# A change to a kernel

A Trainium2 kernel in raw Bass. Each change is traced through the code before it is run; then its result is given, and at the end why.

## The inputs

From the reference program:

~~~python
kernel_name = 'mk_cond_seq_d4_seqx_r4_8f9d6b'
~~~

The reference program's inputs, by name, type and shape:

~~~text
x: float32 [4, 512, 288]
cond_1152: float32 [4, 288]
L0_cond_P: float32 [288, 64]
L0_cond_W: float32 [2016, 288]
L0_cond_b: float32 [2016]
L1_cond_W_qkv: float32 [288, 864]
L1_cond_b_qkv: float32 [864]
L1_cond_W_proj: float32 [288, 288]
L1_cond_b_proj: float32 [288]
L1_cond_W_fc1: float32 [288, 1152]
L1_cond_b_fc1: float32 [1152]
L1_cond_W_fc2: float32 [1152, 288]
L1_cond_b_fc2: float32 [288]
L1_cond_W_ada: float32 [288, 1728]
L1_cond_b_ada: float32 [1728]
L2_cond_w_adaln: float32 [288, 1728]
L2_cond_b_adaln: float32 [1728]
L2_cond_w_qkv: float32 [288, 864]
L2_cond_b_qkv: float32 [864]
L2_cond_w_proj: float32 [288, 288]
L2_cond_b_proj: float32 [288]
L2_cond_w_gate: float32 [288, 4]
L2_cond_w1: float32 [4, 288, 1152]
L2_cond_b1: float32 [4, 1152]
L2_cond_w2: float32 [4, 1152, 288]
L2_cond_b2: float32 [4, 288]
L3_cond_qkv_w: float32 [288, 864]
L3_cond_qkv_b: float32 [864]
L3_cond_out_w: float32 [288, 288]
L3_cond_out_b: float32 [288]
L3_cond_w1: float32 [288, 1152]
L3_cond_b1: float32 [1152]
L3_cond_w2: float32 [1152, 288]
L3_cond_b2: float32 [288]
L3_cond_ada_w: float32 [288, 1728]
L3_cond_ada_b: float32 [1728]
~~~

## The kernel

This version passes the check below. Parts that the changes do not touch are left out, as marked.

~~~python
from contextlib import ExitStack
import concourse.bass as bass
from concourse import mybir
F32 = mybir.dt.float32
F16 = mybir.dt.float16
BF16 = mybir.dt.bfloat16
ALU = mybir.AluOpType
ACT = mybir.ActivationFunctionType
AX_X = mybir.AxisListType.X
# ... lines 10 to 15 stand in the diff
TAYLOR = 13
H, D = 16, 18
NL = 3
# ... lines 19 to 24 stand in the diff
def free_at_start(eng, *sems):
    for sem in sems:
        eng.sem_inc(sem, FREE)
class Order:
    def __init__(self, eng, sem, start=0):
        self.eng, self.sem, self.n = eng, sem, start
    def __call__(self, ins):
        self.n = self.n + 1
        ins.then_inc(self.sem, 1)
# ... lines 34 to 74 stand in the diff
        def sb(name, shape, dt=F32):
            return ctx.enter_context(nc.sbuf_tensor(name, shape, dt))
# ... lines 77 to 126 left out
        eyeB = sb("eye_batches", [D0, 2, B, D0])
# ... lines 128 to 133 stand in the diff
        n2g, alpha, absa = sb("norm2_guarded", [KC, 1]), sb("alpha", [KC, 1]), sb("alpha_abs", [KC, 1])
        zT = sb("z_transposed", [D0, NTOK])
        bank = [ctx.enter_context(nc.psum_tensor(f"bank{i}", [128, 512], F32)) for i in range(8)]
        psq, psr = bank[0], bank[1]
        s_p, s_x, s_c, s_w, s_b = sem("p_in"), sem("x_in"), sem("cond_in"), sem("skew_w_in"), sem("skew_b_in")
        s_ad, s_adb = sem("ada_w_in"), sem("ada_b_in")
        s_clear, s_mask = sem("masks_cleared"), sem("masks_ready")
        s_dve, s_whi, s_wlo = sem("dve_order"), sem("weights_high"), sem("weights_split")
# ... lines 142 to 146 left out
        s_abs, s_hp, s_h = sem("abs_ready"), sem("horner_product"), sem("horner_ready")
# ... lines 148 to 152 left out
        s_mp, s_mr, s_tp, s_md = sem("mod_products"), sem("mod_rows_ready"), sem("mods_transposed"), sem("mods_ready")
# ... lines 154 to 157 left out
        NG, NA = 4, 4
        GW, AW = NSKEW // NG, 6 * C // NA
# ... lines 160 to 166 stand in the diff
            sp.dma_start(cT[:], io["condT"]).then_inc(s_c, 16)
            sp.dma_start(Wsk[:], io["skewT"].rearrange("(c p) n -> p c n", p=KC)).then_inc(s_w, 16)
            sp.dma_start(skb[:], io["skew_b"].partition_broadcast(B)).then_inc(s_b, 16)
            sp.dma_start(Wad[:], io["ada_w0"].rearrange("(c p) n -> p c n", p=KC)).then_inc(s_ad, 16)
            sp.dma_start(bad[:], io["ada_b0"].partition_broadcast(B)).then_inc(s_adb, 16)
            for b in range(B):
                sp.dma_start(X[:, b * NT:(b + 1) * NT, :],
                             io["x"][b].rearrange("(t p) c -> p t c", p=128)).then_inc(s_x, 16)
# ... lines 175 to 181 left out
                off += n
# ... lines 183 to 189 stand in the diff
        @block.gpsimd
        def _(pool):
            free_at_start(pool, s_kept)
            for m, v in ((ident, 0.0), (from_row, 1.0), (eye3, 0.0), (upper, 1.0), (Up, 0.0), (lower, 1.0), (eyeB, 0.0),
# ... lines 194 to 226 left out
        def _(pe):
# ... lines 228 to 235 left out
            def step(k):
# ... lines 237 to 240 left out
                pe.matmul(psr[0:KC, 0:D0], ek[:, 0:1].to_broadcast([KC, KC]), Aw[:, 0, 0:D0],
                          start=True, stop=True).then_inc(s_prod, 1)
            def mods_of(l, k):
# ... lines 244 to 260 stand in the diff
            with pe.Fori(0, WAIT_SKEW) as n:
# ... lines 262 to 361 left out
        def _(dve):
# ... lines 363 to 381 left out
            STEP = 14
            def step(link, k):
# ... lines 384 to 416 left out
                dve.wait_ge(s_dve, link.n)
                dve.tensor_tensor(am[:].unsqueeze(2), Aw[:, :, nxt], from_row[:, :, nxt], ALU.mult).then_inc(s_col, 1)
            def mods_of(l, k, start):
# ... lines 420 to 422 left out
                with dve.Fori(0, MODS) as g:
                    step(Order(dve, s_dve, g * STEP + start), g + k)
# ... lines 425 to 435 stand in the diff
            k, start = 0, link.n
# ... lines 437 to 541 left out
            with dve.Fori(0, B) as b:
# ... lines 543 to 545 left out
                for t in range(NT):
                    xt = X[:, one(b * NT + t), :].squeeze(1)
                    dve.wait_ge(s_dp, FREE + b * NT + t + 1)
                    dve.tensor_tensor(xt, xt, bank[t][:, 0:C], ALU.add).then_inc(s_d, 1)
HD_ROWS = [6 * D, 5 * D, 5 * D]
QK_OFF = [0, 6 * D, 11 * D]
NPARTS = NK * (2 * NK + 1)
NTRI = 6
# ... lines 554 to 560 stand in the diff
    @property
# ... lines 562 to 566 left out
def attention_half(nc, io, T, l):
    X, ident, mods = T["x"], T["ident"], T["mods"]
    with nc.cleanup_on_exit(), ExitStack() as ctx:
        def sb(name, shape, dt=F32):
            return ctx.enter_context(nc.sbuf_tensor(f"a{l}_{name}", shape, dt))
# ... lines 572 to 575 left out
        W = T["w_att"]
        qkb = sb("qk_bias", [6 * D, 2, NK])
        bv = sb("v_bias", [128, C])
        bp = sb("proj_bias", [128, C])
        st6 = sb("ln_stats", [128, NT, 6])
# ... lines 581 to 590 stand in the diff
        QS = sb("q_stack", [128, 2, H, NTOK], BF16)
        KS = sb("k_stack", [128, 2, H, NTOK], BF16)
        MX = sb("minus_max", [128, 2, 16])
        MT = sb("minus_max_T", [16, 2, 128], BF16)
# ... lines 595 to 602 stand in the diff
        mx_banks = [ps(f"mx{i}") for i in range(2)]
        dd_banks = [ps(f"dd{i}") for i in range(2)]
        av = [ps(f"av{i}") for i in range(2)]
        s_small, s_w, s_set = sem("biases_in"), sem("w1_split"), sem("constants_set")
        s_dve, s_var, s_rstd, s_xn = sem("dve_order"), sem("var_ready"), sem("rstd_ready"), sem("xn_ready")
        s_h, s_part, s_V, s_go = sem("h_ready"), sem("qk_parts_ready"), sem("v_ready"), sem("waits_taken")
        s_stk = [sem(f"stack{i}_loaded") for i in range(NTRI)]
        s_st, s_str = sem("st_written"), sem("st_read")
        s_mm, s_mmr = sem("mx_written"), sem("mx_read")
        s_dd, s_ddr = sem("dd_written"), sem("dd_read")
        s_mt, s_md, s_av, s_oT = sem("max_T_ready"), sem("max_row_loaded"), sem("av_unit_done"), sem("o_T_ready")
        s_hi = sem("w1_high")
        s_g, s_O, s_oh = sem("gate_picked"), sem("o_tokens_ready"), sem("o_parts_ready")
# ... lines 616 to 622 left out
        def _(sp):
# ... lines 624 to 627 left out
            def stacks(i):
# ... lines 629 to 631 left out
                for s in range(NTRI):
                    n = min(3, H - 3 * s)
                    for side, S in ((1, KS), (0, QS)):
                        for r, pq in enumerate(PRODUCTS):
                            sp.dma_start(S[r * D:(r + 1) * D, one(i % 2), 3 * s:3 * s + n, :].squeeze(1),
                                         PT3[s * D:(s + 1) * D, side, 0:n, pq[side], :]).then_inc(s_stk[s], 16)
            sp.wait_ge(s_set, 3)
            stacks(0)
# ... lines 640 to 649 stand in the diff
                pool.wait_ge(s_var, i + 1)
                pool.tensor_tensor(rstd[:], ve[:], T["minus_half"][:], ALU.pow).then_inc(s_rstd, 1)
# ... lines 652 to 676 left out
            pool.wait_ge(s_md, 16 * 4 * B)
        @block.scalar
        def _(act):
            free_at_start(act, s_oT, s_str)
            def qkv(i, st):
                act.wait_ge(s_small, 48)
                for n, c in enumerate((0, 2)):
# ... lines 684 to 691 stand in the diff
                    M = HD_ROWS[c]
                    act.wait_ge(s_st, st.n + 1)
                    if n < 2:
                        act.wait_ge(s_h, NK * i + 1 + 2 * n)
                    else:
                        act.wait_ge(s_part, 6 * i + n - 1)
                    act.activation(v32[0:M, n % 2, :], st.bank[0:M, :], ACT.Identity, bias=qkb[0:M, side, c:c + 1],
                                   scale=1.0 / WS).then_inc(s_str, 1)
# ... lines 700 to 722 left out
            attend(B - 1, st)
# ... lines 724 to 741 stand in the diff
                pe.wait_ge(s_h, NK * (i + 1))
# ... lines 743 to 755 stand in the diff
                pe.wait_ge(s_mmr, FREE + mm.n - 1)
                for g in range(4):
                    tr = pe.transpose(mm.bank[:, g * 128:(g + 1) * 128], oT[:, g, t * 128:(t + 1) * 128], ident[:])
                tr.then_inc(s_mm, 1)
                mm.k += 1
            def by_channel(i, t, mm):
# ... lines 762 to 774 stand in the diff
                    pe.wait_ge(s_stk[h // 3], 16 * 12 * (i + 1))
                pe.wait_ge(s_mmr, FREE + mm.n - 1)
                pe.matmul(mm.bank[:], QS[0:KS_ROWS, one(i % 2), h, t * 128:(t + 1) * 128].squeeze(1),
                          KS[0:KS_ROWS, one(i % 2), h, :].squeeze(1), start=True, stop=True).then_inc(s_mm, 1)
# ... lines 779 to 859 left out
            between(B - 1, None, st, mm, dd)
# ... lines 861 to 869 stand in the diff
                dve.sem_inc(s_go, 1)
                for t in range(NT):
                    dve.bn_aggr(mv[:, t, :], st6[:, t, :]).then_inc(s_dve, 1)
                link.pass_by(NT)
                dve.wait_ge(s_dve, link.n)
                dve.tensor_scalar_add(ve[:], mv[:, :, 1:2].squeeze(2), EPS).then_inc(s_var, 1)
# ... lines 876 to 897 stand in the diff
                src = v32[0:M, n % 2, :]
                P = lambda p: PT3[0:M, side, c, p, :]
                dve.wait_ge(s_str, FREE + st.n + 1)
# ... lines 901 to 904 left out
                dve.tensor_tensor(P(2), rest[0:M, :], P(1), ALU.subtract).then_inc(s_part, 1)
# ... lines 906 to 924 left out
            def attend(link, i, mm, dd, last, new=None):
# ... lines 926 to 928 left out
                for U in range(16):
# ... lines 930 to 934 left out
                    for hd in range(4):
                        if hm < H or not last:
                            take_max(i + hm // H, hm % H, hd, mm)
                        if hd == 2 and (hm - 1) % 4 == 3 and (hm - 1 < H or not last):
                            maxima_row(i, (hm - 1) // 4, dd)
            def values_and_gate(i):
                if not first(i):
# ... lines 942 to 966 stand in the diff
                dd.k += 1
                link(dve.tensor_tensor(y, y, gbc[:], ALU.mult))
                xt = X[:, one(i * NT + t), :].squeeze(1)
                link(dve.tensor_tensor(xt, xt, y, ALU.add))
# ... lines 971 to 1002 left out
                    maxima_row(0, 0, dd)
# ... lines 1004 to 1010 stand in the diff
                dd = Uses(dd_banks, TURN_DD * i, BEFORE_DD)
# ... lines 1012 to 1022 left out
def one(n):
# ... lines 1024 to 1029 stand in the diff
    routed = len(passes) > 1
    with nc.cleanup_on_exit(), ExitStack() as ctx:
        def sb(name, shape, dt=F32):
            return ctx.enter_context(nc.sbuf_tensor(f"m{l}_{name}", shape, dt))
        def ps(name):
# ... lines 1035 to 1041 stand in the diff
        b1 = sb("b1", [128, len(passes), NF])
        b2 = sb("b2_rows", [128, len(passes), C])
        st6 = sb("ln_stats", [128, NT, 6])
# ... lines 1045 to 1060 stand in the diff
        sel = sb("selected", [128, NT, NE])
        tot = sb("half_total", [128, NT])
        arg = sb("sigmoid_arg", [128, NT, NE])
        cw = sb("expert_weight", [128, B * NT, NE])
        hb = [ps(f"hidden{i}") for i in range(3)]
        ob = [ps(f"out{t}") for t in range(NT)]
        DD = ps("dd")
        s_small, s_raw2, s_w1, s_w2 = sem("biases_in"), sem("w2_raw_in"), sem("w1_split"), sem("w2_split")
        s_dve, s_var, s_rstd, s_xn, s_h = (sem("dve_order"), sem("var_ready"), sem("rstd_ready"),
                                                   sem("xn_ready"), sem("h_ready"))
        s_dd, s_ddev, s_g, s_th, s_arg, s_cw = (sem("dd_written"), sem("dd_read"), sem("gate_picked"), sem("tanh_ready"),
                                                sem("arg_ready"), sem("weights_ready"))
        s_hb, s_gelu, s_hs, s_out, s_ob, s_x = (sem("hidden_written"), sem("gelu_done"), sem("hidden_split"), sem("out_added"),
                                                sem("out_read"), sem("x_updated"))
        s_hi, s_wlo = sem("weights_high"), sem("attention_weights_split")
        s_wgs, s_clr, s_go = sem("router_w_split"), sem("cleared"), sem("waits_taken")
# ... lines 1077 to 1079 left out
        base_raw = T["raw_count"]
        @block.sync
        def _(sp):
            for n, m in enumerate(passes):
# ... lines 1084 to 1106 stand in the diff
                pool.memset(cmp[:], 0.0).then_inc(s_clr, 1)
            def rsqrt(i):
                pool.wait_ge(s_var, i + 1)
                pool.tensor_tensor(rstd[:], ve[:], T["minus_half"][:], ALU.pow).then_inc(s_rstd, 1)
            rsqrt(0)
            pool.wait_ge(T["s_raw"], base_raw)
            split_w2(pool, raw1, W2[0], s_hi, 0, s_w2)
            for i in range(1, B):
                rsqrt(i)
            done = NF
# ... lines 1117 to 1134 stand in the diff
                    act.wait_ge(s_hb, k + f + 1)
                    act.wait_ge(s_hs, FREE + k + max(0, f - 1))
                    act.activation(g32[:, f % 2, :], hb[f % 3][:], ACT.Gelu_apprx_tanh, bias=b1[:, n, f:f + 1],
                                   scale=1.0 / WS).then_inc(s_gelu, 1)
                act.wait_ge(s_out, FREE + k + NF)
                act.wait_ge(s_x, FREE + (n * B + i) * NT)
                for t in range(NT):
                    act.activation(y[:, t, :], ob[t][:, 0:C], ACT.Copy, scale=1.0 / WS).then_inc(s_ob, 1)
# ... lines 1143 to 1156 left out
        def _(pe):
# ... lines 1158 to 1167 stand in the diff
                pe.wait_ge(s_ddev, FREE + DDL * i + NK)
                for c in range(NK):
                    mm = pe.matmul(DD[:, c * KC:(c + 1) * KC], gcol[:, c:c + 1].to_broadcast([KC, 128]),
# ... lines 1171 to 1186 stand in the diff
                    chunk(i, step)
                elif step == NK:
                    gate(i)
                elif routed and step == NK + 1:
                    router(i)
            def mlp(n, i, ahead=None):
                k = (n * B + i) * NF
                pe.wait_ge(s_h, NK * (i + 1) if n == 0 else NK * B)
                def out(f):
                    if isinstance(i, int) and i == 0 and n == 0 or not isinstance(i, int):
                        pe.wait_ge(s_w2, NF * n + f + 1)
# ... lines 1198 to 1200 left out
                    for t in range(NT):
                        for q, (a, w) in enumerate(SPLITS):
                            mm = pe.matmul(ob[t][:, 0:C], Hs[:, a, f % 3, t * 128:(t + 1) * 128], W2[n % 2][:, w, f, :],
# ... lines 1204 to 1219 stand in the diff
                        layernorm(ahead, PE_STEPS.index(f))
                out(NF - 2)
                if ahead is not None and routed:
# ... lines 1223 to 1233 left out
        def _(dve):
            free_at_start(dve, s_hs, s_x, s_ddev)
            def layernorm(link, i, step):
                dd = DDL * i
                if step == 0:
                    for t in range(NT):
                        link(dve.bn_stats(st6[:, t, :], X[:, one(i * NT + t), :].squeeze(1)))
                    dve.sem_inc(s_go, 1)
                    for t in range(NT):
                        dve.bn_aggr(mv[:, t, :], st6[:, t, :]).then_inc(s_dve, 1)
# ... lines 1244 to 1264 stand in the diff
                    dve.tensor_copy(gbc[:, one(i), :].squeeze(1), DD[:, 0:C]).then_inc(s_ddev, 1)
                elif routed and step == 3 + NK:
                    router(link, i, dd)
            def router(link, i, dd):
                dve.wait_ge(s_dd, dd + NK + 2)
# ... lines 1270 to 1272 left out
                for e in range(NE):
                    for lo, hi, op in ((0, e, ALU.is_ge), (e + 1, NE, ALU.is_gt)):
                        if lo < hi:
                            last = dve.tensor_tensor(cmp[:, :, e, lo:hi], lg[:, :, lo:hi],
# ... lines 1277 to 1288 left out
            def mlp(link, n, i, ahead=None):
# ... lines 1290 to 1303 left out
                for t in range(NT):
# ... lines 1305 to 1309 left out
                    if routed:
                        link(dve.scalar_tensor_tensor(yt, yt, cw[:, one(i * NT + t), n:n + 1].squeeze(1), g, ALU.mult, ALU.mult))
                    else:
                        link(dve.tensor_tensor(yt, yt, g, ALU.mult))
# ... lines 1314 to 1326 stand in the diff
                expert_weights(link, 0)
            start, LN, MLP = link.n, 2 * NT + NK + (6 + 4 + 1 if routed else 0), NF + 2 * NT
# ... lines 1329 to 1338 left out
def tokens(i, t, n, per=NTOK):
    at0 = i * per + t * 128
    return slice(at0, at0 + n) if isinstance(i, int) else bass.ds(at0, n)
NL_RUN = NL
def build(nc, io, out):
    with ExitStack() as ctx:
        def sb(name, shape, dt=F32):
            return ctx.enter_context(nc.sbuf_tensor(name, shape, dt))
        T = {
# ... lines 1348 to 1359 stand in the diff
        for l in range(NL_RUN):
            attention_half(nc, io, T, l)
            mlp_half(nc, io, T, l)
        store(nc, T, out)
def store(nc, T, out):
    with ExitStack() as ctx:
        s_out = nc.alloc_semaphore("out_written")
# ... lines 1367 to 1405 left out
    io = {k: nc.dram_tensor(f"in_{k}", v.shape, mybir.dt.from_np(v.dtype), kind="ExternalInput").ap()
          for k, v in arrays.items()}
# ... lines 1408 to 1411 left out
~~~

## The check

Each version is built for the chip and then run in the instruction-level simulator with its race detector on. The run must end, and the outputs must be finite and agree with the reference within bounds. A version can fail by a data race, a semaphore race, a deadlock, NaN or inf, wrong values, a read of memory that it has not written, or a refusal by the build. The simulator fills memory that was never written with NaN and refuses most reads of bytes that still belong to an earlier tile. The race detector takes semaphore waits and drains, with what follows from them, as order. Queue order serves between TensorE's matmuls and transposes, except in the row-tile case below; on another engine it does not order a compute instruction's write after an earlier compute instruction's read, whatever the distance. It also counts as data races, when nothing orders them, two engines on one PSUM bank and 32-partition quadrant, reads included; two matmuls from different row tiles of one tiling mode into one bank and quadrant; and two Pool instructions in which different Q7 cores both read or both write the same 16 partitions, the cores being counted from each operand's start partition. A wait on an engine's compute instruction covers its earlier compute instructions. Most reads of SBUF or PSUM bytes last written under another tensor's name are refused, padding included.

## Change 1, to the kernel above

~~~diff
--- before.py
+++ after.py
@@ -10,6 +10,9 @@
 B, NTOK, C = 4, 512, 288
 NT = NTOK // 128
 NK, KC = 3, 96
+CR = C - 2 * 128
+KCH = [128, 128, 3 * CR]
+CX = C + 2 * CR
 D0 = 64
 NSKEW = D0 * (D0 - 1) // 2
 NSQ = 18
@@ -19,6 +22,7 @@
 FF = 4 * C
 NF = FF // 128
 NE = 4
+RAW_W1 = 64
 WS = 256.0
 EPS = 1e-6
 FREE = 1
@@ -34,41 +38,65 @@
         self.eng.wait_ge(self.sem, self.n)
     def pass_by(self, count):
         self.n = self.n + count
-def split(pool, hi, lo, src, s_hi, n, s_done):
+SPLITS = [(0, 0), (1, 0), (0, 1)]
+PASSES = [(c, a, w) for c in range(2) for a, w in SPLITS] + [(2, None, None)]
+def part_of(pair, c, part, cols):
+    return pair[0][:, part, c, cols] if c < 2 else pair[1][:, cols]
+def dense(pe, out, lhs, lhs_cols, rhs, rhs_cols, weights_left, sem):
+    for n, (c, a, w) in enumerate(PASSES):
+        l, r = (w, a) if weights_left else (a, w)
+        mm = pe.matmul(out, part_of(lhs, c, l, lhs_cols), part_of(rhs, c, r, rhs_cols), start=(n == 0),
+                       stop=(n == len(PASSES) - 1))
+    if sem is not None:
+        mm.then_inc(sem, 1)
+    return mm
+def split(pool, src, hi, lo, of, s_hi, n, s_done):
     pool.tensor_scalar(src, src, WS, 1.0, ALU.mult, ALU.mult).then_inc(s_hi, 1)
-    pool.wait_ge(s_hi, 2 * n + 1)
+    pool.wait_ge(s_hi, 3 * n + 1)
     pool.tensor_copy(hi, src).then_inc(s_hi, 1)
-    pool.wait_ge(s_hi, 2 * n + 2)
-    pool.tensor_tensor(lo, src, hi, ALU.subtract).then_inc(s_done, 1)
+    pool.wait_ge(s_hi, 3 * n + 2)
+    pool.tensor_tensor(lo, src[of], hi[of], ALU.subtract).then_inc(s_hi, 1)
+    pool.wait_ge(s_hi, 3 * n + 3)
+    pool.sem_inc(s_done, 1)
+ALL, LOW_W, LOW_H = slice(0, 128), slice(2 * CR, 3 * CR), slice(CR, 2 * CR)
+def load_rows(sp, to, src, sem):
+    sp.dma_start(to[:, 0:2, :], src[0:256].rearrange("(c p) n -> p c n", p=128)).then_inc(sem, 16)
+    for j in range(3):
+        sp.dma_start(to[j * CR:(j + 1) * CR, 2, :], src[256:C]).then_inc(sem, 16)
+def by_chunk(staging):
+    return staging[:].rearrange("p (c n) -> p c n", c=3)
 def load_w1(sp, io, to, m, sem):
-    sp.dma_start(to[0:KC, :].rearrange("p (c n) -> p c n", c=NK),
-                 io[f"w1_{m}"].rearrange("(c p) n -> p c n", p=KC)).then_inc(sem, 16)
+    load_rows(sp, by_chunk(to), io[f"w1_{m}"], sem)
 def load_w2(sp, io, to, m, sem):
     sp.dma_start(to[:, 0:NF * C].rearrange("p (f n) -> p f n", f=NF),
                  io[f"w2_{m}"].rearrange("(f p) n -> p f n", p=128)).then_inc(sem, 16)
 def load_attention_weights(sp, io, T, l):
-    v = T["staging"][0:KC, 0:NK * 4 * C].rearrange("p (c n) -> p c n", c=NK)
-    sp.dma_start(v[:, :, 0:3 * C], io[f"qkv_w{l}"].rearrange("(c p) n -> p c n", p=KC)).then_inc(T["s_raw"], 16)
-    sp.dma_start(v[:, :, 3 * C:4 * C], io[f"proj_w{l}"].rearrange("(c p) n -> p c n", p=KC)).then_inc(T["s_raw"], 16)
+    v = by_chunk(T["staging"])
+    load_rows(sp, v[:, :, 0:3 * C], io[f"qkv_w{l}"], T["s_raw"])
+    load_rows(sp, v[:, :, 3 * C:4 * C], io[f"proj_w{l}"], T["s_raw"])
 def split_w1(pool, raw, W1, s_hi, n, s_done):
-    view = raw[0:KC, :].rearrange("p (c n) -> p c n", c=NK)
-    split(pool, W1[:, 0, :, :], W1[:, 1, :, :], view, s_hi, n, s_done)
+    v = by_chunk(raw)
+    split(pool, v[:, 0:2, :], W1[0][:, 0, :, :], W1[0][:, 1, :, :], ALL, s_hi, n, s_done)
+    split(pool, v[0:KCH[2], 2, :], W1[1][:], W1[1][LOW_W, :], LOW_W, s_hi, n + 1, s_done)
 def split_w2(pool, raw, W2, s_hi, n, s_done):
     for f in range(NF):
-        split(pool, W2[:, 0, f, :], W2[:, 1, f, :], raw[:, f * C:(f + 1) * C], s_hi, n + f, s_done)
+        split(pool, raw[:, f * C:(f + 1) * C], W2[:, 0, f, :], W2[:, 1, f, :], ALL, s_hi, n + f, s_done)
 def split_attention_weights(pool, T, s_hi, n, s_done):
-    W = T["w_att"]
-    view = T["staging"][0:KC, 0:NK * 4 * C].rearrange("p (c n) -> p c n", c=NK)
-    for k in range(NK):
+    W, view = T["w_att"], by_chunk(T["staging"])
+    def columns(k, src, place):
+        nonlocal n
+        if k < 2:
+            split(pool, src, place(W[0][:, 0, k, :]), place(W[0][:, 1, k, :]), ALL, s_hi, n, s_done)
+        else:
+            split(pool, src, place(W[1][:]), place(W[1][LOW_W, :]), LOW_W, s_hi, n, s_done)
+        n += 1
+    for k in range(3):
         for side in range(2):
-            heads = view[:, k, side * C:(side + 1) * C].rearrange("p (h d) -> p h d", d=D)
+            heads = view[0:KCH[k], k, side * C:(side + 1) * C].rearrange("p (h d) -> p h d", d=D)
             for c in range(NK):
                 to = side * C + QK_OFF[c]
-                part = lambda p: W[:, p, k, to:to + HD_ROWS[c]].rearrange("p (h d) -> p h d", d=D)
-                split(pool, part(0), part(1), heads[:, c::NK, :], s_hi, n, s_done)
-                n += 1
-        split(pool, W[:, 0, k, 2 * C:], W[:, 1, k, 2 * C:], view[:, k, 2 * C:], s_hi, n, s_done)
-        n += 1
+                columns(k, heads[:, c::NK, :], lambda w: w[:, to:to + HD_ROWS[c]].rearrange("p (h d) -> p h d", d=D))
+        columns(k, view[0:KCH[k], k, 2 * C:], lambda w: w[:, 2 * C:])
 def prepare_and_rotate(nc, io, T):
     X, ident, mods = T["x"], T["ident"], T["mods"]
     with nc.cleanup_on_exit(), ExitStack() as ctx:
@@ -128,6 +156,7 @@
         Wad = sb("ada_weights", [KC, NK, 6 * C])
         bad = sb("ada_bias", [B, 6 * C])
         mrow = sb("mod_rows", [B, 6 * C])
+        mrep = sb("mod_rest_repeated", [B, 4, 3, CR])
         xs = sb("x_of_batch", [128, NT, C])
         xT = sb("x_transposed", [KC, NK, B * NTOK])
         inv = sb("inverse_of_step", [D0, TAYLOR])
@@ -160,7 +189,7 @@
         MODS, HORNER, SQUARES, XT = NA, TAYLOR - 1, NSQ, B
         WAIT_SKEW = 6
         REST = D0 - NL * MODS - WAIT_SKEW - HORNER - SQUARES - XT
-        IJ = [(v, c) for v in range(6) for c in range(NK)]
+        MR = NA + 2
         @block.sync
         def _(sp):
             sp.dma_start(Aw[:, :, 0:D0], io["P"].rearrange("(c p) d -> p c d", p=KC)).then_inc(s_p, 16)
@@ -183,7 +212,7 @@
             for l in range(NL):
                 if l + 1 < NL:
                     sp.wait_ge(s_mp, NA * (l + 1))
-                    sp.wait_ge(s_mr, FREE + NA * (l + 1))
+                    sp.wait_ge(s_mr, FREE + MR * (l + 1))
                     sp.dma_start(Wad[:], io[f"ada_w{l + 1}"].rearrange("(c p) n -> p c n", p=KC)).then_inc(s_ad, 16)
                     sp.dma_start(bad[:], io[f"ada_b{l + 1}"].partition_broadcast(B)).then_inc(s_adb, 16)
             load_attention_weights(sp, io, T, 0)
@@ -244,17 +273,23 @@
                 pe.wait_ge(s_ad, 16 * (l + 1))
                 with pe.Fori(0, MODS) as g:
                     step(g + k)
-                    pe.wait_ge(s_mr, FREE + g + NA * l)
+                    pe.wait_ge(s_mr, FREE + g + MR * l)
                     for c in range(NK):
                         mm = pe.matmul(bank[2][0:B, 0:AW], sT[:, c, :], Wad[:, c, bass.ds(g * AW, AW)],
                                        start=(c == 0), stop=(c == NK - 1))
                     mm.then_inc(s_mp, 1)
-                pe.wait_ge(s_mr, FREE + NA * (l + 1))
+                pe.wait_ge(s_mr, FREE + MR * (l + 1))
                 if l:
                     pe.wait_ge(s_md, l)
-                for n, (v, c) in enumerate(IJ):
-                    mm = pe.transpose(bank[6][0:KC, n * B:(n + 1) * B], mrow[:, v * C + c * KC:v * C + (c + 1) * KC],
-                                      ident[0:B, 0:B])
+                for n, v in enumerate((0, 1, 3, 4)):
+                    for c in range(3):
+                        rows = mrow[:, v * C + c * 128:v * C + (c + 1) * 128] if c < 2 else mrep[:, n, :, :].rearrange("b j r -> b (j r)")
+                        to = (3 * n + c) * B
+                        pe.transpose(bank[6][0:KCH[c], to:to + B], rows, ident[0:B, 0:B])
+                for n, v in enumerate((2, 5)):
+                    for c in range(NK):
+                        to = (3 * (4 + n) + c) * B
+                        mm = pe.transpose(bank[6][0:KC, to:to + B], mrow[:, v * C + c * KC:v * C + (c + 1) * KC], ident[0:B, 0:B])
                 mm.then_inc(s_tp, 1)
             pe.wait_ge(s_p, 16)
             pe.wait_ge(s_mask, 7)
@@ -425,11 +460,17 @@
                     dve.wait_ge(s_mp, g + (NA * l + 1))
                     dve.tensor_tensor(mrow[:, bass.ds(g * AW, AW)], bank[2][0:B, 0:AW], bad[:, bass.ds(g * AW, AW)],
                                       ALU.add).then_inc(s_mr, 1)
+                dve.wait_ge(s_mr, FREE + MR * l + NA)
+                m6 = mrow[:].rearrange("b (v n) -> b v n", n=C)
+                for half in range(2):
+                    dve.tensor_copy(mrep[:, 2 * half:2 * half + 2, :, :], m6[:, 3 * half:3 * half + 2, C - CR:C].unsqueeze(2)
+                                    .to_broadcast([B, 2, 3, CR])).then_inc(s_mr, 1)
                 dve.wait_ge(s_tp, l + 1)
-                src = bank[6][0:KC, 0:len(IJ) * B].rearrange("p (v c b) -> p v c b", v=6, c=NK)
-                for v in range(6):
-                    last = dve.tensor_scalar(mods[:, l, v, :, :], src[:, v, :, :], float(v % 3 == 1), None, ALU.add)
-                last.then_inc(s_md, 1)
+                src = bank[6][:, 0:18 * B].rearrange("p (v c b) -> p v c b", v=6, c=3)
+                for n in range(4):
+                    for c, rows in ((slice(0, 2), 128), (slice(2, 3), KCH[2])):
+                        dve.tensor_scalar(mods[0:rows, l, n, c, :], src[0:rows, n, c, :], float(n % 2), None, ALU.add)
+                dve.tensor_copy(T["gates"][:, l, :, :, :], src[0:KC, 4:6, :, :]).then_inc(s_md, 1)
             def steps_alone(count, k, start):
                 with dve.Fori(0, count) as n:
                     step(Order(dve, s_dve, n * STEP + start), n + k)
@@ -554,7 +595,6 @@
 PRODUCTS = [(0, 0), (0, 1), (0, 2), (1, 0), (1, 1), (2, 0)]
 KS_ROWS = len(PRODUCTS) * D
 LEAD = 6
-SPLITS = [(0, 0), (1, 0), (0, 1)]
 class Uses:
     def __init__(self, banks, turns=0, k=0):
         self.banks, self.turns, self.k = banks, turns, k
@@ -581,10 +621,10 @@
         mv = sb("ln_mean_var", [128, NT, 2])
         ve = sb("ln_var_eps", [128, NT])
         rstd = sb("ln_rstd", [128, NT])
-        xn = sb("normalized", [128, NT, C])
-        hT = sb("h_parts", [KC, 2, NK, NTOK], F16)
-        v32 = sb("h_or_qk32", [6 * D, 2, NTOK])
-        rest = sb("h_or_qk_rest", [6 * D, NTOK])
+        xn = sb("normalized", [128, NT, CX])
+        hT = (sb("h_parts", [128, 2, 2, NTOK], F16), sb("h_rest", [KCH[2], NTOK], F16))
+        v32 = sb("h_or_qk32", [128, 2, NTOK])
+        rest = sb("h_or_qk_rest", [128, NTOK])
         PT3 = sb("qk_parts", [6 * D, 2, NK, 3, NTOK], BF16)
         Vn = sb("v_next", [128, NT, H, D])
         V = sb("v_with_ones", [128, NT, H, 32])
@@ -595,8 +635,8 @@
         E = sb("exp_scores", [128, 2, 4, NTOK])
         oT = sb("o_T", [128, 4, NTOK])
         rs = sb("sum_inverse", [128, H])
-        on = sb("o_normalized", [128, 2, C])
-        oP = sb("o_parts", [KC, 2, 2, NK, 128], F16)
+        on = sb("o_normalized", [128, 2, CX])
+        oP = [(sb(f"o_parts{t}", [128, 2, 2, 128], F16), sb(f"o_rest{t}", [KCH[2], 128], F16)) for t in range(2)]
         gcol = sb("gate_of_batch", [KC, NK])
         gbc = sb("gate_rows", [128, C])
         st_banks = [ps(f"st{i}") for i in range(2)]
@@ -640,10 +680,10 @@
             stacks(1)
             with sp.Fori(0, B - 2) as i:
                 stacks(i + 2)
-            sp.wait_ge(s_w, 1)
+            sp.wait_ge(s_w, 2)
             load_w2(sp, io, T["staging"], T["mlp_of"][l][0], T["s_raw"])
-        w1_raw = T["raw_count"] + 16
-        T["raw_count"] += 32
+        w1_raw = T["raw_count"] + RAW_W1
+        T["raw_count"] += RAW_W1 + 16
         @block.gpsimd
         def _(pool):
             def rsqrt(i):
@@ -684,8 +724,8 @@
                     act.wait_ge(s_st, st.n + 1)
                     if not first(i):
                         act.wait_ge(s_part, 6 * i)
-                    act.activation(v32[0:KC, n, :], st.bank[0:KC, :], ACT.Identity, bias=mods[:, l, 0, c, one(i)],
-                                   scale=mods[:, l, 1, c, one(i)]).then_inc(s_str, 1)
+                    act.activation(v32[0:KCH[c], n, :], st.bank[0:KCH[c], :], ACT.Identity, bias=mods[0:KCH[c], l, 0, c, one(i)],
+                                   scale=mods[0:KCH[c], l, 1, c, one(i)]).then_inc(s_str, 1)
                     st.k += 1
                 for n in range(6):
                     side, c = 1 - n // NK, n % NK
@@ -724,18 +764,11 @@
         @block.tensor
         def _(pe):
             free_at_start(pe, s_av)
-            def dense(out, lhs, rhs, sem_):
-                n = 0
-                for c in range(NK):
-                    for a, w in SPLITS:
-                        mm = pe.matmul(out, lhs(c, a, w), rhs(c, a, w), start=(n == 0), stop=(n == 3 * NK - 1))
-                        n += 1
-                mm.then_inc(sem_, 1)
             def h_chunk(i, c, use, written, read):
-                pe.wait_ge(s_xn, NT * (i + 1))
+                pe.wait_ge(s_xn, 2 * NT * (i + 1))
                 pe.wait_ge(read, FREE + use.n - 1)
                 for t in range(NT):
-                    mm = pe.transpose(use.bank[0:KC, t * 128:(t + 1) * 128], xn[:, t, c * KC:(c + 1) * KC], ident[:])
+                    mm = pe.transpose(use.bank[0:KCH[c], t * 128:(t + 1) * 128], xn[:, t, c * 128:c * 128 + KCH[c]], ident[:])
                 mm.then_inc(written, 1)
                 use.k += 1
             def qk_tile(i, n, st):
@@ -743,13 +776,11 @@
                 pe.wait_ge(s_str, FREE + st.n - 1)
                 side, c = 1 - n // NK, n % NK
                 to = side * C + QK_OFF[c]
-                dense(st.bank[0:HD_ROWS[c], :], lambda k, a, w: W[:, w, k, to:to + HD_ROWS[c]],
-                      lambda k, a, w: hT[:, a, k, :], s_st)
+                dense(pe, st.bank[0:HD_ROWS[c], :], W, slice(to, to + HD_ROWS[c]), hT, slice(0, NTOK), True, s_st)
                 st.k += 1
             def v_tile(t, dd):
                 pe.wait_ge(s_ddr, FREE + dd.n - 1)
-                dense(dd.bank[:, 0:C], lambda k, a, w: hT[:, a, k, t * 128:(t + 1) * 128],
-                      lambda k, a, w: W[:, w, k, 2 * C:3 * C], s_dd)
+                dense(pe, dd.bank[:, 0:C], hT, slice(t * 128, (t + 1) * 128), W, slice(2 * C, 3 * C), False, s_dd)
                 dd.k += 1
             def by_token(i, t, mm):
                 pe.wait_ge(s_oT, FREE + 4 * (i + 1))
@@ -762,13 +793,13 @@
                 pe.wait_ge(s_O, NT * i + t + 1)
                 pe.wait_ge(s_mmr, FREE + mm.n - 1)
                 for c in range(NK):
-                    tr = pe.transpose(mm.bank[0:KC, c * 128:(c + 1) * 128], on[:, t % 2, c * KC:(c + 1) * KC], ident[:])
+                    tr = pe.transpose(mm.bank[0:KCH[c], c * 128:(c + 1) * 128], on[:, t % 2, c * 128:c * 128 + KCH[c]], ident[:])
                 tr.then_inc(s_mm, 1)
                 mm.k += 1
             def proj_tile(i, t, dd):
-                pe.wait_ge(s_oh, NT * i + t + 1)
+                pe.wait_ge(s_oh, 2 * (NT * i + t + 1))
                 pe.wait_ge(s_ddr, FREE + dd.n - 1)
-                dense(dd.bank[:, 0:C], lambda k, a, w: oP[:, t % 2, a, k, :], lambda k, a, w: W[:, w, k, 3 * C:4 * C], s_dd)
+                dense(pe, dd.bank[:, 0:C], oP[t % 2], slice(0, 128), W, slice(3 * C, 4 * C), False, s_dd)
                 dd.k += 1
             def scores_for_max(i, h, t, mm):
                 if t == 0:
@@ -861,9 +892,6 @@
         @block.vector
         def _(dve):
             free_at_start(dve, s_mmr, s_ddr)
-            def split16(link, hi, lo, src):
-                link(dve.tensor_copy(hi, src))
-                return dve.tensor_tensor(lo, src, hi, ALU.subtract)
             def norm(link, i):
                 for t in range(NT):
                     link(dve.bn_stats(st6[:, t, :], X[:, one(i * NT + t), :].squeeze(1)))
@@ -876,22 +904,21 @@
             def normalize(i):
                 dve.wait_ge(s_rstd, i + 1)
                 for t in range(NT):
-                    dve.tensor_scalar(xn[:, t, :], X[:, one(i * NT + t), :].squeeze(1), mv[:, t, 0:1], rstd[:, t:t + 1],
-                                      ALU.subtract, ALU.mult).then_inc(s_xn, 1)
+                    normalized_rows(dve, xn[:, t, :], X[:, one(i * NT + t), :].squeeze(1), mv[:, t, 0:1], rstd[:, t:t + 1], s_xn)
             def modulated(link, i, st, dd):
                 for n, c in enumerate((0, 1, 2)):
-                    src = v32[0:KC, c // 2, :]
+                    src = v32[0:KCH[c], c // 2, :]
                     if c == 1:
-                        src = rest[0:KC, :]
+                        src = rest[:]
                         dve.wait_ge(s_dd, dd.n + 1)
-                        dve.tensor_scalar(src, dd.bank[0:KC, :], mods[:, l, 1, c, one(i)], mods[:, l, 0, c, one(i)],
+                        dve.tensor_scalar(src, dd.bank[:], mods[:, l, 1, c, one(i)], mods[:, l, 0, c, one(i)],
                                           ALU.mult, ALU.add).then_inc(s_ddr, 1)
                         dve.wait_ge(s_ddr, FREE + dd.n + 1)
                         dd.k += 1
                     else:
                         dve.wait_ge(s_str, FREE + st.n + 1)
                         st.k += 1
-                    split16(link, hT[:, 0, c, :], hT[:, 1, c, :], src).then_inc(s_h, 1)
+                    split_chunk(dve, link, hT, c, slice(0, NTOK), src).then_inc(s_h, 1)
             def qk_split(link, i, n, st):
                 side, c = 1 - n // NK, n % NK
                 M = HD_ROWS[c]
@@ -942,25 +969,33 @@
                     dve.wait_ge(s_av, FREE + 16 * i)
                 dve.tensor_copy(V[:, :, :, 0:D], Vn[:]).then_inc(s_V, 1)
                 dve.wait_ge(s_V, i + 1)
-                dve.tensor_copy(gcol[:], mods[:, l, 2, :, one(i)].squeeze(2)).then_inc(s_g, 1)
+                dve.tensor_copy(gcol[:], T["gates"][:, l, 0, :, one(i)].squeeze(2)).then_inc(s_g, 1)
             def o_rows(link, i, t, mm):
                 o = mm.bank[:].rearrange("p (h e) -> p h e", e=32)
                 dve.wait_ge(s_mm, mm.n + 1)
                 link(dve.reciprocal(rs[:], o[:, :, D:D + 1].squeeze(2)))
-                dve.tensor_tensor(on[:, t % 2, :].rearrange("p (h d) -> p h d", d=D), o[:, :, 0:D],
-                                  rs[:].unsqueeze(2).to_broadcast([128, H, D]), ALU.mult).then_inc(s_O, 1)
+                link(dve.tensor_tensor(on[:, t % 2, 0:C].rearrange("p (h d) -> p h d", d=D), o[:, :, 0:D],
+                                       rs[:].unsqueeze(2).to_broadcast([128, H, D]), ALU.mult))
+                dve.tensor_copy(on[:, t % 2, C:CX].rearrange("p (j r) -> p j r", r=CR),
+                                on[:, t % 2, C - CR:C].unsqueeze(1).to_broadcast([128, 2, CR])).then_inc(s_O, 1)
                 dve.wait_ge(s_O, NT * i + t + 1)
                 dve.sem_inc(s_mmr, 1)
                 mm.k += 1
             def o_split(link, i, t, mm):
                 dve.wait_ge(s_mm, mm.n + 1)
-                src = mm.bank[0:KC, 0:NK * 128].rearrange("p (c n) -> p c n", c=NK)
-                split16(link, oP[:, t % 2, 0, :, :], oP[:, t % 2, 1, :, :], src).then_inc(s_oh, 1)
-                dve.wait_ge(s_oh, NT * i + t + 1)
+                whole, low = oP[t % 2]
+                src, srcr = mm.bank[:, 0:256].rearrange("p (c n) -> p c n", c=2), mm.bank[0:KCH[2], 256:384]
+                dve.tensor_copy(whole[:, 0, :, :], src).then_inc(s_dve, 1)
+                dve.tensor_copy(low[:], srcr).then_inc(s_dve, 1)
+                link.pass_by(2)
+                dve.wait_ge(s_dve, link.n)
+                dve.tensor_tensor(whole[:, 1, :, :], src, whole[:, 0, :, :], ALU.subtract).then_inc(s_oh, 1)
+                dve.tensor_tensor(low[LOW_H, :], srcr[LOW_H, :], low[LOW_H, :], ALU.subtract).then_inc(s_oh, 1)
+                dve.wait_ge(s_oh, 2 * (NT * i + t + 1))
                 dve.sem_inc(s_mmr, 1)
                 mm.k += 1
             def update(link, i, t, dd):
-                y = xn[:, t, :]
+                y = xn[:, t, 0:C]
                 dve.wait_ge(s_dd, dd.n + 1)
                 dve.scalar_tensor_tensor(y, dd.bank[:, 0:C], 1.0 / WS, bp[:], ALU.mult, ALU.add).then_inc(s_ddr, 1)
                 dve.wait_ge(s_ddr, FREE + dd.n + 1)
@@ -1004,7 +1039,7 @@
             dve.wait_ge(s_set, 3)
             values_and_gate(0)
             between(link, None, 1, st, mm, dd)
-            before, turn = link.n, 8 + 3 + 18 + NT * (1 + 1 + 2)
+            before, turn = link.n, 8 + 3 + 18 + NT * (2 + 2 + 2)
             with dve.Fori(0, B - 2) as i:
                 link = Order(dve, s_dve, i * turn + before)
                 st, mm = Uses(st_banks, TURN_ST * i, BEFORE_ST + ATT_ST), Uses(mx_banks, TURN_MM * i, BEFORE_MM)
@@ -1024,6 +1059,17 @@
     return slice(n, n + 1) if isinstance(n, int) else bass.ds(n, 1)
 def first(i):
     return isinstance(i, int) and i == 0
+def normalized_rows(dve, to, x, mean, rstd, sem):
+    dve.tensor_scalar(to[:, 0:C], x, mean, rstd, ALU.subtract, ALU.mult).then_inc(sem, 1)
+    dve.tensor_scalar(to[:, C:CX].rearrange("p (j r) -> p j r", r=CR), x[:, C - CR:C].unsqueeze(1).to_broadcast([128, 2, CR]),
+                      mean, rstd, ALU.subtract, ALU.mult).then_inc(sem, 1)
+def split_chunk(dve, link, pair, c, cols, src):
+    if c < 2:
+        hi = part_of(pair, c, 0, cols)
+        link(dve.tensor_copy(hi, src))
+        return dve.tensor_tensor(part_of(pair, c, 1, cols), src, hi, ALU.subtract)
+    link(dve.tensor_copy(pair[1][:, cols], src))
+    return dve.tensor_tensor(pair[1][LOW_H, cols], src[LOW_H], pair[1][LOW_H, cols], ALU.subtract)
 def mlp_half(nc, io, T, l):
     X, ident, mods = T["x"], T["ident"], T["mods"]
     passes = T["mlp_of"][l]
@@ -1035,7 +1081,7 @@
             return ctx.enter_context(nc.psum_tensor(f"m{l}_{name}", [128, 512], F32))
         def sem(name):
             return nc.alloc_semaphore(f"m{l}_{name}")
-        W1 = [T["w1_parts"]] + ([sb("w1_odd", [KC, 2, NK, FF], F16)] if routed else [])
+        W1 = [T["w1_parts"]] + ([(sb("w1_odd", [128, 2, 2, FF], F16), sb("w1_odd_rest", [KCH[2], FF], F16))] if routed else [])
         W2 = [sb("w2_even", [128, 2, NF, C], F16)] + ([sb("w2_odd", [128, 2, NF, C], F16)] if routed else [])
         raw1 = T["staging"]
         raw2 = sb("w2_raw", [128, NF * C]) if routed else None
@@ -1045,16 +1091,16 @@
         mv = sb("ln_mean_var", [128, NT, 2])
         ve = sb("ln_var_eps", [128, NT])
         rstd = sb("ln_rstd", [128, NT])
-        xn = sb("normalized", [128, NT, C])
-        h32 = sb("h32", [KC, NTOK])
-        hT = sb("h_parts", [KC, 2, NK, B * NTOK], F16)
+        xn = sb("normalized", [128, NT, CX])
+        h32 = sb("h32", [128, NTOK])
+        hT = (sb("h_parts", [128, 2, 2, B * NTOK], F16), sb("h_rest", [KCH[2], B * NTOK], F16))
         gcol = sb("gate_of_batch", [KC, NK])
         gbc = sb("gate_rows", [128, B, C])
         g32 = sb("hidden32", [128, 2, NTOK])
         Hs = sb("hidden_parts", [128, 2, 3, NTOK], F16)
         y = sb("branch", [128, NT, C])
-        wg = sb("router_w", [KC, NK, NE])
-        wgs = sb("router_w_parts", [KC, 2, NK, NE], F16)
+        wg = sb("router_w", [128, 3, NE])
+        wgs = (sb("router_w_parts", [128, 2, 2, NE], F16), sb("router_w_rest", [KCH[2], NE], F16))
         lg = sb("logits", [128, NT, NE])
         cmp = sb("beaten_by", [128, NT, NE, NE])
         rank = sb("rank", [128, NT, NE])
@@ -1084,23 +1130,23 @@
                 sp.dma_start(b1[:, n, :], io[f"b1_{m}"]).then_inc(s_small, 16)
                 sp.dma_start(b2[:, n, :], io[f"b2_{m}"].partition_broadcast(128)).then_inc(s_small, 16)
             if routed:
-                sp.dma_start(wg[:], io["gate_w"].rearrange("(c p) n -> p c n", p=KC)).then_inc(s_small, 16)
+                load_rows(sp, wg[:], io["gate_w"], s_small)
             for n, m in enumerate(passes[1:], 1):
                 if n == 1:
                     sp.wait_ge(s_w2, NF)
                 else:
-                    sp.wait_ge(s_w1, n - 1)
+                    sp.wait_ge(s_w1, 2 * (n - 1))
                 load_w1(sp, io, raw1, m, T["s_raw"])
                 if n > 1:
                     sp.wait_ge(s_w2, NF * n)
                 load_w2(sp, io, raw2, m, s_raw2)
             if l + 1 < NL:
                 if routed:
-                    sp.wait_ge(s_w1, len(passes) - 1)
+                    sp.wait_ge(s_w1, 2 * (len(passes) - 1))
                 else:
                     sp.wait_ge(s_w2, NF)
                 load_attention_weights(sp, io, T, l + 1)
-        T["raw_count"] = base_raw + 16 * (len(passes) - 1) + (32 if l + 1 < NL else 0)
+        T["raw_count"] = base_raw + RAW_W1 * (len(passes) - 1) + (2 * RAW_W1 if l + 1 < NL else 0)
         @block.gpsimd
         def _(pool):
             if routed:
@@ -1117,18 +1163,18 @@
             for n in range(1, len(passes)):
                 if n >= 2:
                     pool.wait_ge(s_out, FREE + NF * B * (n - 1))
-                pool.wait_ge(T["s_raw"], base_raw + 16 * n)
+                pool.wait_ge(T["s_raw"], base_raw + RAW_W1 * n)
                 split_w1(pool, raw1, W1[n % 2], s_hi, done, s_w1)
                 pool.wait_ge(s_raw2, 16 * n)
-                split_w2(pool, raw2, W2[n % 2], s_hi, done + 1, s_w2)
-                done += 1 + NF
+                split_w2(pool, raw2, W2[n % 2], s_hi, done + 2, s_w2)
+                done += 2 + NF
             if l + 1 < NL:
                 pool.wait_ge(T["s_raw"], T["raw_count"])
                 split_attention_weights(pool, T, s_hi, done, s_wlo)
         @block.scalar
         def _(act):
             free_at_start(act, s_gelu, s_ob)
-            act.wait_ge(s_small, 32 * len(passes) + (16 if routed else 0))
+            act.wait_ge(s_small, 32 * len(passes) + (RAW_W1 if routed else 0))
             def hidden(n, i):
                 k = (n * B + i) * NF
                 for f in range(NF):
@@ -1158,10 +1204,10 @@
             free_at_start(pe, s_out)
             def chunk(i, c):
                 dd = DDL * i
-                pe.wait_ge(s_xn, NT * (i + 1))
+                pe.wait_ge(s_xn, 2 * NT * (i + 1))
                 pe.wait_ge(s_ddev, FREE + dd + c)
                 for t in range(NT):
-                    mm = pe.transpose(DD[0:KC, t * 128:(t + 1) * 128], xn[:, t, c * KC:(c + 1) * KC], ident[:])
+                    mm = pe.transpose(DD[0:KCH[c], t * 128:(t + 1) * 128], xn[:, t, c * 128:c * 128 + KCH[c]], ident[:])
                 mm.then_inc(s_dd, 1)
             def gate(i):
                 pe.wait_ge(s_g, i + 1)
@@ -1171,16 +1217,11 @@
                                    ident[0:KC, 0:KC], start=True, stop=True)
                 mm.then_inc(s_dd, 1)
             def router(i):
-                pe.wait_ge(s_wgs, 1)
+                pe.wait_ge(s_wgs, 2)
                 pe.wait_ge(s_ddev, FREE + DDL * i + NK + 1)
                 pe.wait_ge(s_h, NK * (i + 1))
                 for t in range(NT):
-                    n = 0
-                    for c in range(NK):
-                        for a, w in SPLITS:
-                            mm = pe.matmul(DD[:, t * NE:(t + 1) * NE], hT[:, a, c, tokens(i, t, 128)], wgs[:, w, c, :],
-                                           start=(n == 0), stop=(n == 3 * NK - 1))
-                            n += 1
+                    mm = dense(pe, DD[:, t * NE:(t + 1) * NE], hT, tokens(i, t, 128), wgs, slice(0, NE), False, None)
                 mm.then_inc(s_dd, 1)
             def layernorm(i, step):
                 if step < NK:
@@ -1204,16 +1245,10 @@
                                            start=(f == 0 and q == 0), stop=(f == NF - 1 and q == 2))
                     mm.then_inc(s_out, 1)
                 if n:
-                    pe.wait_ge(s_w1, n)
+                    pe.wait_ge(s_w1, 2 * n)
                 for f in range(NF):
                     pe.wait_ge(s_gelu, FREE + k + max(0, f - 2))
-                    q = 0
-                    for c in range(NK):
-                        for a, w in SPLITS:
-                            mm = pe.matmul(hb[f % 3][:], W1[n % 2][:, w, c, f * 128:(f + 1) * 128],
-                                           hT[:, a, c, tokens(i, 0, NTOK)], start=(q == 0), stop=(q == 3 * NK - 1))
-                            q += 1
-                    mm.then_inc(s_hb, 1)
+                    dense(pe, hb[f % 3][:], W1[n % 2], slice(f * 128, (f + 1) * 128), hT, tokens(i, 0, NTOK), True, s_hb)
                     if f >= 2:
                         out(f - 2)
                     if ahead is not None and f in PE_STEPS:
@@ -1244,21 +1279,20 @@
                     link.pass_by(NT)
                     dve.wait_ge(s_dve, link.n)
                     dve.tensor_scalar_add(ve[:], mv[:, :, 1:2].squeeze(2), EPS).then_inc(s_var, 1)
-                    dve.tensor_copy(gcol[:], mods[:, l, 5, :, one(i)].squeeze(2)).then_inc(s_g, 1)
+                    dve.tensor_copy(gcol[:], T["gates"][:, l, 1, :, one(i)].squeeze(2)).then_inc(s_g, 1)
                 elif step == 1:
                     dve.wait_ge(s_rstd, i + 1)
                     for t in range(NT):
-                        dve.tensor_scalar(xn[:, t, :], X[:, one(i * NT + t), :].squeeze(1), mv[:, t, 0:1], rstd[:, t:t + 1],
-                                          ALU.subtract, ALU.mult).then_inc(s_xn, 1)
+                        normalized_rows(dve, xn[:, t, :], X[:, one(i * NT + t), :].squeeze(1), mv[:, t, 0:1],
+                                        rstd[:, t:t + 1], s_xn)
                 elif 2 <= step < 2 + NK:
                     c = step - 2
                     dve.wait_ge(s_dd, dd + c + 1)
-                    dve.tensor_scalar(h32[:], DD[0:KC, :], mods[:, l, 4, c, one(i)], mods[:, l, 3, c, one(i)],
+                    rows = KCH[c]
+                    dve.tensor_scalar(h32[0:rows], DD[0:rows, :], mods[0:rows, l, 3, c, one(i)], mods[0:rows, l, 2, c, one(i)],
                                       ALU.mult, ALU.add).then_inc(s_ddev, 1)
                     dve.wait_ge(s_ddev, FREE + dd + c + 1)
-                    v = lambda p: hT[:, p, c, tokens(i, 0, NTOK)]
-                    link(dve.tensor_copy(v(0), h32[:]))
-                    dve.tensor_tensor(v(1), h32[:], v(0), ALU.subtract).then_inc(s_h, 1)
+                    split_chunk(dve, link, hT, c, tokens(i, 0, NTOK), h32[0:rows, :]).then_inc(s_h, 1)
                     dve.wait_ge(s_h, NK * i + c + 1)
                 elif step == 2 + NK:
                     dve.wait_ge(s_dd, dd + NK + 1)
@@ -1314,13 +1348,17 @@
                     dve.tensor_tensor(xt, xt, yt, ALU.add).then_inc(s_x, 1)
                 if ahead is not None and routed:
                     expert_weights(link, ahead)
-            dve.wait_ge(s_small, 32 * len(passes) + (16 if routed else 0))
+            dve.wait_ge(s_small, 32 * len(passes) + (RAW_W1 if routed else 0))
             link = Order(dve, s_dve)
             if routed:
                 dve.wait_ge(s_clr, 1)
-                link(dve.tensor_scalar(wg[:], wg[:], WS, None, ALU.mult))
-                link(dve.tensor_copy(wgs[:, 0, :, :], wg[:]))
-                dve.tensor_tensor(wgs[:, 1, :, :], wg[:], wgs[:, 0, :, :], ALU.subtract).then_inc(s_wgs, 1)
+                whole, low = wg[:, 0:2, :], wg[0:KCH[2], 2, :]
+                for v in (whole, low):
+                    link(dve.tensor_scalar(v, v, WS, None, ALU.mult))
+                link(dve.tensor_copy(wgs[0][:, 0, :, :], whole))
+                link(dve.tensor_copy(wgs[1][:], low))
+                dve.tensor_tensor(wgs[0][:, 1, :, :], whole, wgs[0][:, 0, :, :], ALU.subtract).then_inc(s_wgs, 1)
+                dve.tensor_tensor(wgs[1][LOW_W, :], low[LOW_W], wgs[1][LOW_W, :], ALU.subtract).then_inc(s_wgs, 1)
             for step in range(4 + NK):
                 layernorm(link, 0, step)
             if routed:
@@ -1348,12 +1386,13 @@
             "x": sb("x_tokens", [128, B * NT, C]),
             "ident": sb("identity", [128, 128]),
             "minus_half": sb("minus_half", [128, NT]),
-            "mods": sb("mods", [KC, NL, 6, NK, B]),
+            "mods": sb("mods", [128, NL, 4, 3, B]),
+            "gates": sb("gates", [KC, NL, 2, NK, B]),
             "staging": sb("raw_weights", [128, NK * FF]),
-            "w_att": sb("w_att_parts", [KC, 2, NK, 4 * C], F16),
-            "w1_parts": sb("w1_parts", [KC, 2, NK, FF], F16),
+            "w_att": (sb("w_att_parts", [128, 2, 2, 4 * C], F16), sb("w_att_rest", [KCH[2], 4 * C], F16)),
+            "w1_parts": (sb("w1_parts", [128, 2, 2, FF], F16), sb("w1_rest", [KCH[2], FF], F16)),
             "s_raw": nc.alloc_semaphore("raw_weights_in"),
-            "raw_count": 32,
+            "raw_count": 2 * RAW_W1,
             "mlp_of": [[0], [1, 2, 3, 4], [5]],
         }
         prepare_and_rotate(nc, io, T)
~~~

### Trace

1. The diff in order, without judgement.
 - Constants: CR=32, KCH=[128,128,96], CX=352, RAW_W1=64.
 - Helpers: `PASSES`, `part_of`, `dense`; `split` with a third s_hi increment, an own wait and a `sem_inc`; `load_rows`; W1, w_att, hT, oP and wgs become pairs (whole, rest).
 - Prepare: `mrep`, s_mr counted by MR=6, 18 transposes into bank[6], mods [128,..,4,3,B], gates [96,..].
 - Attention: xn and on widen to 352 columns; s_w 2, s_xn doubled, s_oh doubled, turn constant.
 - MLP: the same, with s_w1 doubled, s_small +64, s_wgs 2.

2. Arithmetic of the packed chunk. Is a 96-row matmul equal to the three products it replaces? `load_rows` puts source rows 256:288 at partitions 0, 32 and 64 of chunk 2. `split` copies 96 rows to hi and rewrites LOW_W=64:96 with src minus hi, so weights are [hi, hi, lo]. `split_chunk` rewrites LOW_H=32:64, so activations are [hi, lo, hi]. Products: hi·hi, lo·hi, hi·lo, which is `SPLITS`. For c<2, `l, r = (w, a)` when weights are left picks `pair[0][:, part, c, cols]`; storage is [128, part, chunk, n] in W and hT alike. Seven matmuls, start on n=0, stop on n=6. The arithmetic stands.

3. Pool split. `lo` now starts at partition 64, so its first core serves partitions 64:80, which core 4 serves in the copy starting at 0. The Trainium skill's GPSIMD page says successive Pool instructions do not synchronise the cores. Is each neighbour ordered? n=0: scale makes s_hi 1, wait 1; copy makes 2, wait 2; lo makes 3, wait 3; only then `pool.sem_inc(s_done, 1)` and the next scale. Trip n=1 waits 4, 5, 6. Both sides of the offset instruction have waits. Its operands all start at 64, so it agrees with itself; the in-place subtract is elementwise.

4. Split counts. split_w1 takes two indices, n and n+1. In the MLP `done` starts at 9, split_w1 uses 9 and 10, split_w2 uses 11 to 19, `done += 2 + NF` gives 20. Attention: 3·(2·3+1)=21 as before. s_done per split_w1 is 2: `sp.wait_ge(s_w, 2)`, `2 * (n - 1)`, `2 * (len(passes) - 1)`, `pe.wait_ge(s_w1, 2 * n)` all follow. The hidden attention call to split_w1 is not printed; nothing shown makes its index wrong.

5. s_raw. load_rows issues 4 DMAs, 64. Attention weights: two calls, 128; initial raw_count 2·64. In attention w1_raw=128+64=192, then w2 +16 gives 208, equal to RAW_W1+16 added. MLP layer 0 waits 208, then adds 128. Layer 1: 336+64=400, 416; passes 480, 544, 608; then +128. Each wait demands the full sum of all DMAs issued by then, since the next load waits on the split. No partial count can satisfy a wait.

6. Unwritten bytes. staging and wg rows 96:128 of chunk 2 are never loaded. Readers of the packed chunk: `v[0:KCH[2], 2, :]`, `view[0:KCH[k], k, ...]`, `low = wg[0:KCH[2], 2, :]`. All stop at 96. mods rows 96:128 in c=2 are not written; readers use `mods[0:KCH[c]...]` or `mods[0:rows...]`, and the full read in `modulated` is for c=1 only. Closed.

7. Modulation rows. Does mrep race with mrow? DVE raises s_mr 4 times, waits FREE+6l+4, then makes two copies: v 0,1 then 3,4, columns 256:288 broadcast three times. PE waits FREE+6(l+1): 7, 13, 19. For l=1 the DVE overwrites mrow, which its own copies read at l=0; queue order would not serve. But DVE waited `s_tp, l + 1`, which PE raised after s_mr 7, so those reads are done. PE trip g=0, l=1 waits 1+0+6=7, consistent.

8. Index of mods. Transposed n=0..3 is v=0,1,3,4; add float(n%2) gives 1 to scales. Attention uses 0 bias and 1 scale; MLP mult 3, add 2. Gates at columns 4:6 of the (v c b) view, copied without addition; both gcol reads use [l, 0] and [l, 1]. s_md is on the last DVE instruction, which covers the earlier ones. Any other use of bank[6]'s fourth quadrant lies in left-out lines.

9. Widened xn. normalized_rows raises s_xn twice per t: 8 per batch; PE waits 2·NT·(i+1): 8, 16, 24, 32. Chunk 2 transposes columns 256:352, the three copies. Could the next normalize overwrite columns 288:352 while PE still reads? `modulated` waits s_str (c=0, 2) and s_dd (c=1), which follow the transposes; in the MLP it waits s_dd. Ordered. `y = xn[:, t, 0:C]` keeps update inside.

10. o path. The on copy reads what the preceding `link` waited for. o_split: two copies, pass_by(2), wait, two subtracts, s_oh 2 each, wait before `sem_inc(s_mmr)`. Each subtract takes one PSUM input and one SBUF input, legal for VectorE; low starts at partition 32 in all operands. Links per t: o_rows 2, o_split 2, update 2, matching `NT * (2 + 2 + 2)`; 8+3+18 is unchanged because split_chunk links once per chunk.

11. MLP remainder. s_small: load_rows gives 64, both waits use RAW_W1. Router set-up links four times before `start = link.n`; two s_wgs increments, wait 2. Its low subtract has both SBUF inputs at partition 64, one quadrant, so the skill's VectorE hang condition is not met. h32 is reused only after `s_h, NK * i + c + 1`.

12. PSUM and space. dd, st, DD and mx banks gain the fourth quadrant, but each hand-over is the same semaphore pair. K=128 and K=96 matmuls both start at partition 0, so one row tile position. Space: w_att falls from 13824 to 11520 bytes a partition, hT likewise falls, while xn gains 1024, on 512, mrep 1536. The totals fall.

13. Weighing. The riskiest new access is the Pool subtract at partition 64, closed by `pool.wait_ge(s_hi, 3 * n + 3)` after it and `3 * n + 2` before. The loop constant of s_dve also matches. No fault was found in the printed lines; the forecast is a pass, with the residue in left-out lines that might still use the old shapes.

Verdict before the run: it passes the check (chance of passing: 85 in 100).

### Result

The version passed the check.

## Why change 1 passed

A near version failed with a data race:

~~~text
RaceCondition: Serialization hazard (Pool instruction with Q7 core 0 reading SBUF partitions 64-79 then Pool instruction with Q7 core 4 reading SBUF partitions 64-79): the earlier instruction is Pool instruction #336 and engine Pool is only synchronized with Pool instructions through #335 when the current instruction issues; two Q7 cores both reading, or both writing, the same 16 SBUF partitions at the same time can corrupt data and hang the Pool engine (seen on trn2 hardware). Make the Pool engine wait for the earlier instruction's completion before it issues the current one.
Earlier instruction:
[cut]
~~~

From that version to this one:

~~~diff
--- before.py
+++ after.py
@@ -53,8 +53,10 @@
 def split(pool, src, hi, lo, of, s_hi, n, s_done):
     pool.tensor_scalar(src, src, WS, 1.0, ALU.mult, ALU.mult).then_inc(s_hi, 1)
-    pool.wait_ge(s_hi, 2 * n + 1)
+    pool.wait_ge(s_hi, 3 * n + 1)
     pool.tensor_copy(hi, src).then_inc(s_hi, 1)
-    pool.wait_ge(s_hi, 2 * n + 2)
-    pool.tensor_tensor(lo, src[of], hi[of], ALU.subtract).then_inc(s_done, 1)
+    pool.wait_ge(s_hi, 3 * n + 2)
+    pool.tensor_tensor(lo, src[of], hi[of], ALU.subtract).then_inc(s_hi, 1)
+    pool.wait_ge(s_hi, 3 * n + 3)
+    pool.sem_inc(s_done, 1)
 ALL, LOW_W, LOW_H = slice(0, 128), slice(2 * CR, 3 * CR), slice(CR, 2 * CR)
 def load_rows(sp, to, src, sem):
~~~

The riskiest place is `split` on the packed chunk. With `of` equal to `LOW_W`, `pool.tensor_tensor(lo, src[of], hi[of], ALU.subtract)` has operands starting at partition 64, so core 0 serves 64-79. The next `pool.tensor_scalar(src, src, WS, ...)` starts at partition 0, so there core 4 serves 64-79.

The GPSIMD skill page says consecutive Pool instructions are no barrier between Q7 cores. The message supplies the deciding rule: two cores both reading, or both writing, the same 16 partitions need a wait for the earlier instruction's completion.

In the near version the subtract raised only `s_done`, and Pool did not wait on it before the next scaling. That matches the message: core 0, then core 4, on 64-79, with Pool synchronised only through #335 and #336 the earlier instruction. The cut text leaves the pair unnamed; likely it is this subtract and the scaling of a following split.

Here the subtract raises `s_hi`, `pool.wait_ge(s_hi, 3 * n + 3)` follows, and only then `pool.sem_inc(s_done, 1)`. The wait `3 * n + 2` guards the side towards the copy.

The kernel before the change had no wait after its subtract either; there the subtract's operands started at partition 0, like its neighbours', so each core kept its own partitions. The chip was not run.

The trace in hindsight. The forecast was right, and step 3 decided it: it named cores 0 and 4 on 64:80 and the waits 3n+2 and 3n+3. The near version's message confirms that hazard.

Step 12 is false in "dd, st, DD and mx banks gain the fourth quadrant". Those banks already reached it: `dd.bank[:, 0:C]`, `DD[:, c * KC:(c + 1) * KC]` and `mm.bank[:]` span 128 partitions, and st held `HD_ROWS[0]` = 6·18 = 108 rows. Only the chunk footprints grew, from 96 to 128 rows for chunks 0 and 1.

Step 6 is too broad in saying that staging rows 96:128 of chunk 2 are never loaded: that holds for `load_rows`, but `load_w2` writes staging columns 0:2592 on all 128 partitions, and chunk 2 starts at column 2304. Its conclusion stands, because the readers of the packed chunk stop at row 96.

Steps 4 and 8 left the attention call of `split_w1` and other uses of bank[6] to unprinted lines; the pass settles both for the check.

To carry over. When a Pool compute instruction is moved to operands that start at another partition than its neighbours', check for a completion wait on both sides of it, even where the neighbours only read the same rows.
